# A change to a kernel

A Trainium2 kernel in Tile for eight cores. Each change is traced through the code before it is run; then its result is given, and at the end why.

## The reference

~~~python
import numpy as np
import jax
import jax.numpy as jnp
def _softmax(x, axis=-1):
    return jax.nn.softmax(x, axis=axis)
def _gelu(x):
    return jax.nn.gelu(x, approximate=True)
def _silu(x):
    return jax.nn.silu(x)
def _sigmoid(x):
    return jax.nn.sigmoid(x)
def _layernorm(x, axis=-1, eps=1e-05):
    m = jnp.mean(x, axis=axis, keepdims=True)
    v = jnp.var(x, axis=axis, keepdims=True)
    return (x - m) / jnp.sqrt(v + eps)
def _scatter_add(tgt, idx, src, axis=0):
    return tgt.at[idx].add(src)
def _segment_sum(src, seg, n):
    return jax.ops.segment_sum(src, seg, n)
kernel_name = 'mk_prb_d1_jaxref_r8_dca872'
def setup_float32(seed: int=0):
    np.random.seed(seed)
    _w = jnp.asarray
    def _L0_attn_setup():
        import jax, jax.numpy as jnp
        import numpy as np
        EMB = 128
        HEADS = 16
        HEAD_SIZE = EMB // HEADS
        B, T = (2, 256)
        key = jax.random.key(0)
        k1, k2, k3 = jax.random.split(key, 3)
        x = jax.random.normal(k1, (B, T, EMB), dtype=jnp.float32)
        w_qkv = jax.random.normal(k2, (EMB, 3 * EMB), dtype=jnp.float32) * EMB ** (-0.5)
        w_proj = jax.random.normal(k3, (EMB, EMB), dtype=jnp.float32) * EMB ** (-0.5)
        b_proj = jnp.zeros((EMB,), dtype=jnp.float32)
        return {'x': x, 'w_qkv': w_qkv, 'w_proj': w_proj, 'b_proj': b_proj}
    _L0_attn_in = _L0_attn_setup()
    def _L0_ffn_setup():
        import jax, jax.numpy as jnp
        import numpy as np
        HIDDEN = 128
        INTER = 512
        N_EXPERTS = 8
        TOP_K = 2
        INIT_STD = 0.02
        key = jax.random.key(0)
        ks = jax.random.split(key, 6)
        x = jax.random.normal(ks[0], (2, 128, HIDDEN), dtype=jnp.float32)
        Wg = jax.random.normal(ks[1], (N_EXPERTS, HIDDEN), dtype=jnp.float32) * INIT_STD
        W1 = jax.random.normal(ks[2], (N_EXPERTS, HIDDEN, INTER), dtype=jnp.float32) * INIT_STD
        b1 = jnp.zeros((N_EXPERTS, INTER), dtype=jnp.float32)
        W2 = jax.random.normal(ks[3], (N_EXPERTS, INTER, HIDDEN), dtype=jnp.float32) * INIT_STD
        b2 = jnp.zeros((N_EXPERTS, HIDDEN), dtype=jnp.float32)
        return {'x': x, 'Wg': Wg, 'W1': W1, 'b1': b1, 'W2': W2, 'b2': b2}
    _L0_ffn_in = _L0_ffn_setup()
    _d = {'L0_attn_x': _L0_attn_in['x'], 'L0_attn_w_qkv': _L0_attn_in['w_qkv'], 'L0_attn_w_proj': _L0_attn_in['w_proj'], 'L0_attn_b_proj': _L0_attn_in['b_proj'], 'L0_ffn_Wg': _L0_ffn_in['Wg'], 'L0_ffn_W1': _L0_ffn_in['W1'], 'L0_ffn_b1': _L0_ffn_in['b1'], 'L0_ffn_W2': _L0_ffn_in['W2'], 'L0_ffn_b2': _L0_ffn_in['b2']}
    _x0 = _d['L0_attn_x']
    _d['L0_attn_x'] = jax.random.normal(jax.random.fold_in(jax.random.key(0), 1), (4, 1024, 128), dtype=_x0.dtype)
    del _x0
    return _d
def reference_float32(L0_attn_x, L0_attn_w_qkv, L0_attn_w_proj, L0_attn_b_proj, L0_ffn_Wg, L0_ffn_W1, L0_ffn_b1, L0_ffn_W2, L0_ffn_b2):
    def _L0_attn_ref(x, w_qkv, w_proj, b_proj):
        import jax, jax.numpy as jnp
        import numpy as np
        EMB = 128
        HEADS = 16
        HEAD_SIZE = EMB // HEADS
        B, T = (2, 256)
        Bb, Tt, C = x.shape
        qkv = x @ w_qkv
        q, k, v = jnp.split(qkv, 3, axis=-1)
        q = q.reshape(Bb, Tt, HEADS, HEAD_SIZE).transpose(0, 2, 1, 3)
        k = k.reshape(Bb, Tt, HEADS, HEAD_SIZE).transpose(0, 2, 1, 3)
        v = v.reshape(Bb, Tt, HEADS, HEAD_SIZE).transpose(0, 2, 1, 3)
        scale = HEAD_SIZE ** (-0.5)
        wei = jnp.einsum('bhqd,bhkd->bhqk', q, k) * scale
        causal = jnp.tril(jnp.ones((Tt, Tt), dtype=bool))
        wei = jnp.where(causal, wei, -jnp.inf)
        wei = jax.nn.softmax(wei, axis=-1)
        out = jnp.einsum('bhqk,bhkd->bhqd', wei, v)
        out = out.transpose(0, 2, 1, 3).reshape(Bb, Tt, C)
        out = out @ w_proj + b_proj
        return out
    def _L0_ffn_ref(x, Wg, W1, b1, W2, b2):
        import jax, jax.numpy as jnp
        import numpy as np
        HIDDEN = 128
        INTER = 512
        N_EXPERTS = 8
        TOP_K = 2
        INIT_STD = 0.02
        orig_shape = x.shape
        xt = x.reshape(-1, HIDDEN)
        T = xt.shape[0]
        logits = xt @ Wg.T
        topk_logits, topk_idx = jax.lax.top_k(logits, TOP_K)
        w = jax.nn.softmax(topk_logits, axis=-1)
        rows = jnp.arange(T)[:, None]
        gates = jnp.zeros((T, N_EXPERTS), xt.dtype).at[rows, topk_idx].add(w)
        h = jnp.einsum('th,ehi->tei', xt, W1) + b1
        h = jax.nn.gelu(h, approximate=False)
        o = jnp.einsum('tei,eih->teh', h, W2) + b2
        y = jnp.einsum('te,teh->th', gates, o)
        return y.reshape(orig_shape)
    x = L0_attn_x
    xn = _layernorm(x, axis=-1)
    x = x + _L0_attn_ref(xn, L0_attn_w_qkv, L0_attn_w_proj, L0_attn_b_proj) + _L0_ffn_ref(xn, L0_ffn_Wg, L0_ffn_W1, L0_ffn_b1, L0_ffn_W2, L0_ffn_b2)
    return x
_drawn_inputs = setup_float32
def setup_float32(seed=0):
    import zlib
    import numpy as np
    out = dict(_drawn_inputs(seed))
    spreads = {'L0_attn_b_proj': (0.0, 0.1), 'L0_ffn_b1': (0.0, 0.483), 'L0_ffn_b2': (0.0, 0.1)}
    factors = {}
    for name, (base, spread) in spreads.items():
        noise = np.random.default_rng([zlib.crc32(name.encode()), seed]).standard_normal(out[name].shape)
        drawn = base * np.exp(spread * noise) if base else spread * noise
        out[name] = jnp.asarray(drawn.astype(out[name].dtype))
    for name, factor in factors.items():
        out[name] = (out[name] * factor).astype(out[name].dtype)
    return out
def setup_inputs():
    return {k: jnp.asarray(v).astype(jnp.bfloat16) for k, v in setup_float32(0).items()}
def reference(**inputs):
    out = reference_float32(**{k: v.astype(jnp.float32) for k, v in inputs.items()})
    return jax.tree.map(lambda v: v.astype(jnp.bfloat16), out)
~~~

## The kernel

This version passes the check below. Parts that the changes do not touch are left out, as marked.

~~~python
import contextlib
import concourse.bass as bass
import concourse.tile as tile
from concourse import mybir
from concourse.masks import make_identity
BF = mybir.dt.bfloat16
F32 = mybir.dt.float32
I32 = mybir.dt.int32
ACTF = mybir.ActivationFunctionType
ALU = mybir.AluOpType
ET = mybir.EngineType
AX = mybir.AxisListType
PSUM = bass.MemoryType.PSUM
SCALE = 8 ** -0.5
BOUND = 70.0
CAP = 192
FILL = (4, 3, 2, 2, 2, 2, 2, 2, 2, 1, 0, 0, 0, 0, 0, 0, 0, 0, 0)
def input_shard_spec():
    return {"L0_attn_x": (("core_a", "core_b"), None, None)}
def kernel(tc, ins, outs):
    nc = tc.nc
    x = ins["L0_attn_x"]
    wqkv, wproj, bproj = ins["L0_attn_w_qkv"], ins["L0_attn_w_proj"], ins["L0_attn_b_proj"]
    Wg, W1, b1, W2, b2 = (ins["L0_ffn_" + k] for k in ("Wg", "W1", "b1", "W2", "b2"))
    out = outs[0]
    with contextlib.ExitStack() as st:
        cst = st.enter_context(tc.tile_pool(name="cst", bufs=1))
        pp = st.enter_context(tc.tile_pool(name="pp", bufs=3))
        sm = st.enter_context(tc.tile_pool(name="sm", bufs=2))
        psS = st.enter_context(tc.tile_pool(name="psS", bufs=3, space=PSUM))
        psA = st.enter_context(tc.tile_pool(name="psA", bufs=1, space=PSUM))
        def misc(shape, dt, name):
            return psA.tile(shape, dt, name=name, tag="misc")
        xin = cst.tile([128, 8, 128], BF, name="xin")
        xv = x[0].rearrange("(g j p) c -> g p j c", g=2, j=4)
        nc.sync.dma_start(out=xin[:, 0:2, :], in_=xv[0, :, 0:2, :])
        nc.scalar.dma_start(out=xin[:, 2:4, :], in_=xv[0, :, 2:4, :])
        wq = cst.tile([128, 384], BF, name="wq")
        nc.sync.dma_start(out=wq[:], in_=wqkv[:, :])
        nc.scalar.dma_start(out=xin[:, 4:8, :], in_=xv[1])
        wg = cst.tile([8, 128], BF, name="wg")
        nc.sync.dma_start(out=wg[:], in_=Wg[:, :])
        wp = cst.tile([128, 128], BF, name="wp")
        wpv = wproj.rearrange("(i jh r) c -> jh i r c", i=4, jh=2)
        for jh in range(2):
            nc.sync.dma_start(out=wp[64 * jh:64 * jh + 64, :], in_=wpv[jh])
        b2p = cst.tile([9, 128], BF, name="b2p")
        nc.sync.dma_start(out=b2p[0:8, :], in_=b2[:, :])
        nc.sync.dma_start(out=b2p[8:9, :], in_=bproj[:].unsqueeze(0))
        par_sp = nc.sync.partition_id() % 2
        xo = cst.tile([128, 4, 128], BF, name="xo")
        xov = x[0].rearrange("(c p two) d -> two p c d", p=128, two=2)
        nc.sync.dma_start(out=xo[:], in_=xov[bass.ds(par_sp, 1), :, :, :].squeeze(0))
        b1s = cst.tile([8, 512], BF, name="b1s")
        nc.sync.dma_start(out=b1s[:], in_=b1[:, :])
        w1 = cst.tile([128, 8, 512], BF, name="w1")
        w2 = cst.tile([128, 8, 4, 128], BF, name="w2")
        w1l = cst.tile([128, 8, 512], BF, name="w1l")
        for g in range(2):
            nc.sync.dma_start(out=w1[:, 4 * g:4 * g + 4, :], in_=W1[4 * g:4 * g + 4].rearrange("e h i -> h e i"))
            nc.sync.dma_start(out=w1l[:, 4 * g:4 * g + 4, :], in_=W1[4 * g:4 * g + 4, 127, :].unsqueeze(0).broadcast_to([128, 4, 512]))
        for g in range(2):
            nc.sync.dma_start(out=w2[:, 4 * g:4 * g + 4], in_=W2[4 * g:4 * g + 4].rearrange("e (k p) h -> p e k h", p=128))
        w1f = cst.tile([128, 8, 512], BF, name="w1f")
        regs = {}
        warm = cst.tile([128, 512], BF, name="warm")
        epst = cst.tile([128, 1], F32, name="epst")
        dmy = cst.tile([128, 1], F32, name="dmy")
        iot = cst.tile([128, 258], F32, name="iot")
        nc.gpsimd.iota(iot[:], pattern=[[1, 258]], base=0, channel_multiplier=-1, allow_small_or_imprecise_dtypes=True)
        ident = cst.tile([128, 128], BF, name="ident")
        msk = cst.tile([128, 64], BF, name="msk")
        ut = cst.tile([128, 128], BF, name="ut")
        def first():
            nc.vector.memset(warm[:], 0.0)
            regs["t"] = nc.tensor.partition_id() % 2
            wps = psA.tile([128, 512], F32, name="wps", tag="acc")
            for k in range(9):
                nc.tensor.matmul(wps[:], lhsT=warm[:, 0:128], rhs=warm[:], start=True, stop=True)
            nc.vector.memset(epst[:], 1e-5)
            nc.vector.memset(dmy[:], 0.0)
            regs["v"] = nc.vector.partition_id() % 2
            nc.vector.tensor_scalar(out=ident[:], in0=iot[:, 0:128], scalar1=0.0, scalar2=None, op0=ALU.is_equal)
            nc.vector.tensor_scalar(out=msk[:], in0=iot[:, 0:130].rearrange("p (q two) -> p two q", two=2)[:, bass.ds(regs["v"], 1), 0:64].squeeze(1),
                                    scalar1=0.0, scalar2=None, op0=ALU.is_ge)
            nc.vector.tensor_scalar(out=ut[:], in0=iot[:, 0:128], scalar1=0.0, scalar2=None, op0=ALU.is_ge)
        cm = cst.tile([128, 4, 4, 4, 8], BF, name="cm")
        nc.gpsimd.memset(cm[:].bitcast(F32), 0.0)
        for j in range(4):
            nc.gpsimd.memset(cm[:, j, :, j, :], 1.0)
        vz = cst.tile([128, 8, 8, 4, 16], BF, name="vz")
        def vz_fill(g):
            nc.gpsimd.memset(vz[:, 4 * g:4 * g + 4].bitcast(F32), 0.0)
            for kb in range(4 * g, 4 * g + 4):
                nc.gpsimd.memset(vz[:, kb, :, 1:3, 8:16], 1.0)
        wv = cst.tile([128, 8, 2, 8], BF, name="wv")
        for jl in range(2):
            nc.gpsimd.tensor_copy(out=wv[:, :, 1 - jl, :], in_=wq[:, 256:384].rearrange("c (a jl d) -> c a jl d", jl=2, d=8)[:, :, jl, :])
        vz_fill(0)
        ioe = cst.tile([128, 8], F32, name="ioe")
        nc.gpsimd.iota(ioe[:], pattern=[[1, 8]], base=0, channel_multiplier=0, allow_small_or_imprecise_dtypes=True)
        iop = cst.tile([128, 1], F32, name="iop")
        nc.gpsimd.iota(iop[:], pattern=[[1, 1]], base=0, channel_multiplier=1, allow_small_or_imprecise_dtypes=True)
        blk = cst.tile([128, 16], BF, name="blk")
# ... lines 105 to 108 left out
        ios = cst.tile([128, CAP, 8], BF, name="ios")
        nc.gpsimd.iota(ios[:], pattern=[[1, CAP], [0, 8]], base=0, channel_multiplier=0, allow_small_or_imprecise_dtypes=True)
        ones = cst.tile([128, 128], BF, name="ones")
        nc.gpsimd.memset(ones[:], 1.0)
        iop2 = cst.tile([128, 1], F32, name="iop2")
# ... lines 114 to 117 left out
        wz = cst.tile([128, 4, 128], BF, name="wz")
        def make_wz():
            nc.vector.tensor_tensor(out=wz[:], in0=cm[:].rearrange("p j a b d -> p j (a b d)"),
                                    in1=wq[:, 0:128].unsqueeze(1).broadcast_to([128, 4, 128]), op=ALU.mult)
        stt = cst.tile([128, 8, 6], F32, name="stt")
        mv = cst.tile([128, 8, 2], F32, name="mv")
        rs = cst.tile([128, 8], F32, name="rs")
        nb = cst.tile([128, 8], F32, name="nb")
        xn = cst.tile([128, 8, 128], BF, name="xn")
        xnT = cst.tile([128, 2, 512], BF, name="xnT")
        kT = cst.tile([128, 1024], BF, name="kT")
        qz = cst.tile([128, 4, 512], BF, name="qz")
        MAGIC = float(0x5f3759df - 0x400000)
        def ln_stats(*js):
            for j in js:
                nc.vector.bn_stats(out=stt[:, j, :], in_=xin[:, j, :])
            for j in js:
                nc.vector.bn_aggr(out=mv[:, j, :], in_=stt[:, j, :])
        def ln_norm_first():
            sd = sm.tile([128, 4], F32, name="sd")
            nc.scalar.activation(out=sd[:], in_=mv[:, 0:4, 1], func=ACTF.Sqrt, bias=epst[:, 0:1])
            ln_stats(4)
            nc.vector.reciprocal(out=rs[:, 0:4], in_=sd[:])
            nc.vector.scalar_tensor_tensor(out=nb[:, 0:4], in0=mv[:, 0:4, 0], scalar=-1.0, in1=rs[:, 0:4], op0=ALU.mult, op1=ALU.mult)
            for j in (0, 2, 3):
                nc.vector.tensor_scalar(out=xn[:, j, :], in0=xin[:, j, :], scalar1=mv[:, j, 0:1], scalar2=rs[:, j:j + 1],
                                        op0=ALU.subtract, op1=ALU.mult)
            nc.scalar.activation(out=xn[:, 1, :], in_=xin[:, 1, :], func=ACTF.Identity, scale=rs[:, 1:2], bias=nb[:, 1:2])
            nc.scalar.activation(out=dmy[:], in_=dmy[:], func=ACTF.Exp)
        w4 = cst.tile([128, 4], F32, name="w4")
        si = cst.tile([128, 4], I32, name="si")
        y0 = cst.tile([128, 4], F32, name="y0")
        ya = cst.tile([128, 4], F32, name="ya")
        t4 = cst.tile([128, 4], F32, name="t4")
        def ln_seed():
            nc.vector.tensor_scalar(out=w4[:], in0=mv[:, 4:8, 1], scalar1=1e-5, scalar2=0.5, op0=ALU.add, op1=ALU.mult)
            nc.vector.tensor_scalar(out=si[:], in0=w4[:].bitcast(I32), scalar1=1, scalar2=None, op0=ALU.logical_shift_right)
            nc.vector.tensor_scalar(out=y0[:].bitcast(I32), in0=si[:], scalar1=-1.0, scalar2=MAGIC, op0=ALU.mult, op1=ALU.add)
        def ln_newton(it):
            y, o = (y0[:], ya[:]) if it == 0 else (ya[:], rs[:, 4:8])
            nc.vector.tensor_tensor(out=t4[:], in0=y, in1=y, op=ALU.mult)
            nc.vector.tensor_tensor(out=t4[:], in0=t4[:], in1=w4[:], op=ALU.mult)
            nc.vector.scalar_tensor_tensor(out=o, in0=t4[:], scalar=1.5, in1=y, op0=ALU.subtract, op1=ALU.mult)
        def ln_norm():
            for j in range(4, 8):
                nc.vector.tensor_scalar(out=xn[:, j, :], in0=xin[:, j, :], scalar1=mv[:, j, 0:1], scalar2=rs[:, j:j + 1],
                                        op0=ALU.subtract, op1=ALU.mult)
        def xn_transpose(g):
            tp = misc([128, 512], BF, "tp")
            for j in range(4):
                nc.tensor.transpose(tp[:, 128 * j:128 * j + 128], xn[:, 4 * g + j, :], ident[:])
            return tp
        def xn_evac(g, tp):
            nc.vector.tensor_copy(out=xnT[:, g], in_=tp[:])
        def all_cols(g):
            return xnT[:, g]
        def own_cols(g, par):
            return xnT[:, g].rearrange("c (n two) -> c two n", two=2)[:, bass.ds(par, 1)].squeeze(1)
        def qk(g):
            pk = [psS.tile([128, 2, 512], F32, name="pk", tag="S") for u in range(2)]
            keep_warm(pk[1][:, 0, :], 3)
            nc.tensor.matmul(pk[0][:, 0, :], lhsT=wq[:, 128:256], rhs=all_cols(g), start=True, stop=True)
            for j in range(4):
                nc.tensor.matmul(pk[j // 2][:, 1, 256 * (j % 2):256 * (j % 2) + 256], lhsT=wz[:, j, :], rhs=own_cols(g, regs["t"]), start=True, stop=True)
            return pk
        def qk_evac(g, pk):
            o = 512 * g
            nc.vector.tensor_copy(out=kT[:, o:o + 512], in_=pk[0][:, 0, :])
            for u in range(2):
                nc.scalar.copy(out=qz[:, 2 * u:2 * u + 2, 256 * g:256 * g + 256], in_=pk[u][:, 1, :].rearrange("p (j n) -> p j n", j=2))
        def k_late():
            pk = misc([128, 512], F32, "pkl")
            nc.tensor.matmul(pk[:], lhsT=wq[:, 128:256], rhs=all_cols(1), start=True, stop=True)
            nc.vector.tensor_copy(out=kT[:, 512:1024], in_=pk[:])
        def q_late(u):
            pk = misc([128, 2, 256], F32, "pkq")
            for j in range(2):
                nc.tensor.matmul(pk[:, j, :], lhsT=wz[:, 2 * u + j, :], rhs=own_cols(1, regs["t"]), start=True, stop=True)
            nc.vector.tensor_copy(out=qz[:, 2 * u:2 * u + 2, 256:512], in_=pk[:])
        def vv(g):
            o = 512 * g
            pv = misc([128, 4, 128], F32, "pv")
            for k in range(4):
                nc.tensor.matmul(pv[:, k, :], lhsT=all_cols(g)[:, 128 * k:128 * k + 128], rhs=wv[:].rearrange("c a s d -> c (a s d)"), start=True, stop=True)
            nc.vector.tensor_copy(out=vz[:, 4 * g:4 * g + 4, :, 1:3, 0:8].rearrange("p k a s d -> p (k a) s d"),
                                  in_=pv[:].rearrange("p k (a s d) -> p (k a) s d", s=2, d=8))
        xq = cst.tile([128, 512], BF, name="xq")
        gt = cst.tile([128, 4, 9], F32, name="gt")
        gT = cst.tile([9, 512], BF, name="gT")
        pm = cst.tile([128, 4, 8], BF, name="pm")
        sel = cst.tile([128, 4, 8], BF, name="sel")
        gb = cst.tile([128, 4, 9], BF, name="gb")
        cnt = cst.tile([1, 1], F32, name="cnt")
        D = [cst.tile([128, CAP, 8], BF, name="D%d" % c) for c in range(4)]
        xno = cst.tile([128, 4, 128], BF, name="xno")
        xg = cst.tile([128, 8, CAP], BF, name="xg")
        gbx = cst.tile([128, 8, 512], BF, name="gbx")
        grx = cst.tile([128, 4, 512], BF, name="grx")
        pT = cst.tile([8, 512], BF, name="pT")
        pb = cst.tile([128, 8, 512], BF, name="pb")
        pr = cst.tile([128, 4, 512], BF, name="pr")
        GT = cst.tile([128, 12, 512], BF, name="GT")
        osb = cst.tile([128, 12, 128], BF, name="osb")
        pdr = [nc.dram_tensor("slot_rows%d" % k, [8, 512], BF) for k in range(2)]
        unsafe = cst.tile([1, 1], I32, name="unsafe")
        wgT = cst.tile([128, 8], BF, name="wgT")
        lg = cst.tile([128, 4, 8], F32, name="lg")
        mx = cst.tile([128, 4, 8], F32, name="mx")
        mi = cst.tile([128, 4, 8], mybir.dt.uint32, name="mi")
        mif = cst.tile([128, 4, 2], F32, name="mif")
        dl = cst.tile([128, 4], F32, name="dl")
        ed = cst.tile([128, 4], F32, name="ed")
        wt = cst.tile([128, 4, 2], F32, name="wt")
        e1 = cst.tile([128, 4], F32, name="e1")
        oh = cst.tile([128, 2, 4, 8], F32, name="oh")
        og = cst.tile([128, 2, 4, 8], F32, name="og")
        pmf = cst.tile([128, 4, 8], F32, name="pmf")
        nc.gpsimd.memset(gt[:], 1.0)
        def make_wgT():
            tg = misc([128, 8], BF, "tg")
            nc.tensor.transpose(tg[:], wg[:], ident[0:8, 0:8])
            nc.vector.tensor_copy(out=wgT[:], in_=tg[:])
        def late_xn():
            tp = xn_transpose(1)
            xn_evac(1, tp)
        def own_chunk(c):
            return own_cols(c // 2, regs["t"])[:, 128 * (c % 2):128 * (c % 2) + 128]
        def logits():
            pg = misc([128, 4, 8], F32, "pg")
            for c in range(4):
                nc.tensor.matmul(pg[:, c, :], lhsT=own_chunk(c), rhs=wgT[:], start=True, stop=True)
            nc.vector.tensor_copy(out=lg[:], in_=pg[:])
        def top2():
            for c in range(4):
                nc.vector.max(out=mx[:, c, :], in_=lg[:, c, :])
            for c in range(4):
                nc.vector.max_index(out=mi[:, c, :], in_max=mx[:, c, :], in_values=lg[:, c, :])
            nc.vector.tensor_tensor(out=dl[:], in0=mx[:, :, 1], in1=mx[:, :, 0], op=ALU.subtract)
            nc.vector.tensor_copy(out=mif[:], in_=mi[:, :, 0:2])
            for k in range(2):
                nc.vector.tensor_tensor(out=oh[:, k], in0=ioe[:].unsqueeze(1).broadcast_to([128, 4, 8]),
                                        in1=mif[:, :, k].unsqueeze(2).broadcast_to([128, 4, 8]), op=ALU.is_equal)
            nc.vector.tensor_tensor(out=sel[:], in0=oh[:, 0], in1=oh[:, 1], op=ALU.add)
        def weights_exp():
            nc.scalar.activation(out=ed[:], in_=dl[:], func=ACTF.Exp)
        def weights(k):
            if k == 0:
                nc.vector.tensor_scalar(out=e1[:], in0=ed[:], scalar1=1.0, scalar2=None, op0=ALU.add)
            if k == 1:
                nc.vector.reciprocal(out=wt[:, :, 0], in_=e1[:])
            if k == 2:
                nc.vector.tensor_tensor(out=wt[:, :, 1], in0=wt[:, :, 0], in1=ed[:], op=ALU.mult)
            if k == 3:
                for v in range(2):
                    nc.vector.tensor_tensor(out=og[:, v], in0=oh[:, v], in1=wt[:, :, v].unsqueeze(2).broadcast_to([128, 4, 8]), op=ALU.mult)
            if k == 4:
                nc.vector.tensor_tensor(out=gt[:, :, 0:8], in0=og[:, 0], in1=og[:, 1], op=ALU.add)
            if k == 5:
                nc.vector.tensor_copy(out=gb[:], in_=gt[:])
        def gate_rows():
            tgt = misc([9, 512], BF, "tgt")
            for c in range(4):
                nc.tensor.transpose(tgt[:, 128 * c:128 * (c + 1)], gb[:, c, :], ident[:])
            nc.vector.tensor_copy(out=gT[:], in_=tgt[:])
            row_dma(pdr[1], gT[0:8, :], gbx, grx)
            nc.sync.dma_start(out=w1f[127:128, :, :], in_=b1[:, :].unsqueeze(0))
        def row_dma(dr, src, full, half):
            nc.sync.dma_start(out=dr[:, :], in_=src)
            nc.sync.dma_start(out=full[:], in_=dr[:, :].unsqueeze(0).broadcast_to([128, 8, 512]))
            prv = dr[:, :].rearrange("(u v) n -> v u n", v=2)
            for v in range(2):
                nc.sync.dma_start(out=half[64 * v:64 * v + 64], in_=prv[v].unsqueeze(0).broadcast_to([64, 4, 512]))
        def slots():
            pc = misc([128, 5, 8], F32, "pc")
            nc.tensor.matmul(pc[:, 0:4, :], lhsT=ut[:], rhs=sel[:], start=True, stop=False, skip_group_check=True)
            for c in range(4):
                nc.tensor.matmul(pc[:, c + 1:5, :], lhsT=ones[:], rhs=sel[:, c, :].unsqueeze(1).broadcast_to([128, 4 - c, 8]),
                                 start=False, stop=(c == 3), skip_group_check=True)
            nc.vector.tensor_tensor(out=pmf[:], in0=pc[:, 0:4, :], in1=sel[:], op=ALU.mult)
            nc.vector.tensor_reduce(out=cnt[:], in_=pc[0:1, 4, :], axis=AX.X, op=ALU.max)
            nc.vector.tensor_scalar(out=pm[:], in0=pmf[:], scalar1=-1.0, scalar2=250.0, op0=ALU.add, op1=ALU.min)
        def slot_rows():
            tpm = misc([8, 512], BF, "tpm")
            for c in range(4):
                nc.tensor.transpose(tpm[:, 128 * c:128 * (c + 1)], pm[:, c, :], ident[:])
            nc.vector.tensor_copy(out=pT[:], in_=tpm[:])
            row_dma(pdr[0], pT[:], pb, pr)
        def own_rows():
            txo = misc([128, 4, 128], BF, "txo")
            for c in range(4):
                nc.tensor.transpose(txo[:, c, :], own_chunk(c), ident[:])
            nc.vector.tensor_copy(out=xno[:], in_=txo[:])
            nc.vector.memset(xno[:, :, 127:128], 1.0)
        def make_D(c):
            nc.vector.tensor_tensor(out=D[c][:], in0=ios[:], in1=pm[:, c, :].unsqueeze(1).broadcast_to([128, CAP, 8]), op=ALU.is_equal)
        def dispatch_mm(b):
            if True:
                px = misc([128, 64, 8], F32, "px")
                for c in range(4):
                    nc.tensor.matmul(px[:], lhsT=xno[:, c, :], rhs=D[c][:, 64 * b:64 * b + 64, :], start=(c == 0), stop=(c == 3))
                nc.vector.tensor_copy(out=xg[:, :, 64 * b:64 * b + 64].rearrange("p e s -> p s e"), in_=px[:])
        def make_GT(k):
            src, ix = (pb[:, 4 * k:4 * k + 4], iop) if k < 2 else (pr[:], iop2)
            nc.vector.tensor_scalar(out=GT[:, 4 * k:4 * k + 4, :], in0=src, scalar1=ix[:, 0:1], scalar2=None, op0=ALU.is_equal)
        def gate_GT(k):
            src = gbx[:, 4 * k:4 * k + 4] if k < 2 else grx[:]
            nc.vector.tensor_tensor(out=GT[:, 4 * k:4 * k + 4, :], in0=GT[:, 4 * k:4 * k + 4, :], in1=src, op=ALU.mult)
        gel = [cst.tile([128, 4, CAP], BF, name="gel%d" % e) for e in range(8)]
        def up(e):
            ph = psS.tile([128, 2, 512], F32, name="ph", tag="S")
            for k in range(4):
                nc.tensor.matmul(ph[:, k // 2, CAP * (k % 2):CAP * (k % 2) + CAP], lhsT=w1f[:, e, 128 * k:128 * k + 128], rhs=xg[:, e, :], start=True, stop=True)
            return ph
        def gelu(e, ph):
            nc.scalar.activation(out=gel[e][:].rearrange("p (a b) s -> p a (b s)", b=2), in_=ph[:, 0:2, 0:2 * CAP], func=ACTF.Gelu)
        def down(q):
            po = misc([128, 4, 128], F32, "po")
            for a in range(4):
                t = 4 * q + a
                if t < 8:
                    for k in range(4):
                        nc.tensor.matmul(po[:, a, :], lhsT=gel[t][:, k, 0:128], rhs=w2[:, t, k, :], start=(k == 0), stop=(k == 3))
                else:
                    for v in range(2):
                        e = 2 * (t - 8) + v
                        for k in range(4):
                            nc.tensor.matmul(po[64 * v:64 * v + 64, a, :], lhsT=gel[e][:, k, 128:CAP], rhs=w2[:, e, k, :], start=(k == 0), stop=(k == 3),
                                             tile_position=(0, 64 * v))
            nc.vector.tensor_copy(out=osb[:, 4 * q:4 * q + 4, :], in_=po[:])
        am = cst.tile([128, 6], F32, name="am")
        qa = cst.tile([128, 512], BF, name="qa")
        kk = cst.tile([128, 1024], BF, name="kk")
        def guard_squares():
            for g in range(2):
                nc.gpsimd.tensor_tensor(out=kk[:, 512 * g:512 * g + 512], in0=kT[:, 512 * g:512 * g + 512], in1=kT[:, 512 * g:512 * g + 512], op=ALU.mult)
            nc.gpsimd.tensor_tensor(out=qa[:], in0=qz[:, 0, :], in1=qz[:, 1, :], op=ALU.add)
            nc.gpsimd.tensor_tensor(out=qa[:], in0=qa[:], in1=qz[:, 2, :], op=ALU.add)
            nc.gpsimd.tensor_tensor(out=qa[:], in0=qa[:], in1=qz[:, 3, :], op=ALU.add)
            nc.gpsimd.tensor_tensor(out=qa[:], in0=qa[:], in1=qa[:], op=ALU.mult)
        def guard_max():
            for t, w in ((kk, 512), (qa, 256)):
                while w >= 64:
                    nc.vector.tensor_tensor(out=t[:, 0:w], in0=t[:, 0:w], in1=t[:, w:2 * w], op=ALU.max)
                    w //= 2
            nc.vector.tensor_reduce(out=am[:, 4:5], in_=kk[:, 0:64], axis=AX.X, op=ALU.max)
            nc.vector.tensor_reduce(out=am[:, 5:6], in_=qa[:, 0:64], axis=AX.X, op=ALU.max)
        def guard():
            qk1 = cst.tile([128, 1], BF, name="qk1")
            nc.vector.tensor_tensor(out=qk1[:], in0=am[:, 4:5], in1=am[:, 5:6], op=ALU.mult)
            ph = misc([1, 16], F32, "phb")
            nc.tensor.matmul(ph[:], lhsT=qk1[:], rhs=blk[:], start=True, stop=True)
            bm = cst.tile([1, 1], F32, name="bm")
            nc.vector.tensor_reduce(out=bm[:], in_=ph[:], axis=AX.X, op=ALU.max)
            ok = cst.tile([1, 2], F32, name="ok")
            nc.vector.tensor_scalar(out=ok[:, 0:1], in0=bm[:], scalar1=(BOUND / SCALE) ** 2 / 8 if BOUND > 0 else -1.0, scalar2=None, op0=ALU.is_le)
            nc.vector.tensor_scalar(out=ok[:, 1:2], in0=cnt[:], scalar1=CAP + 0.5, scalar2=None, op0=ALU.is_le)
            nc.vector.tensor_tensor(out=ok[:, 0:1], in0=ok[:, 0:1], in1=ok[:, 1:2], op=ALU.mult)
            nc.vector.tensor_scalar(out=unsafe[:], in0=ok[:, 0:1], scalar1=0.0, scalar2=None, op0=ALU.is_equal)
        SEG = [(0, 256), (256, 128), (384, 128)]
        def sets_of(sg):
            f = [([(j, k, 128 * k, 128) for k in range(4)], 512, None) for j in range(4)]
            if sg == 0:
                return [([(j, 3, 0, 64), (j, 1, 64, 192), (j, 0, 256, 256)], 512, "X") for j in range(4)] + [([(j, 2, 128 * j, 128) for j in range(4)], 512, "Y")]
            if sg == 1:
                return f + [([(2 * u + v, kb, 192 * v + col, w) for v in range(2) for (kb, col, w) in ((5, 0, 64), (4, 64, 128))], 384, "G") for u in range(2)]
            return f + [([(j, 7, 0, 64), (j, 6, 64, 128), (j, 4, 192, 128), (j, 5, 320, 128)], 448, "H") for j in range(4)]
        def keep_warm(dst, n):
            for k in range(n):
                nc.tensor.matmul(dst, lhsT=warm[:, 0:128], rhs=warm[:], start=True, stop=True, skip_group_check=True)
        def do_S(sg, s, nf):
            ps = [psS.tile([128, 2, 512], F32, name="ps", tag="S") for u in range(2)]
            keep_warm(ps[0][:, 0, :], nf)
            q1 = sum(SEG[sg])
            for j, kb, col, n in s[0]:
                for i in range(4):
                    nc.tensor.matmul(ps[i // 2][:, i % 2, col:col + n], lhsT=kT[32 * i:32 * i + 32, 128 * kb:128 * kb + 128],
                                     rhs=qz[32 * i:32 * i + 32, j, q1 - n:q1], start=True, stop=True)
            return ps
        def do_exp(sg, s, ps, mid=None):
            pt = pp.tile([128, 4, 512], BF, name="pt", tag="pt")
            w, kind = s[1:]
            for u in range(2):
                nc.scalar.activation(out=pt[:, 2 * u:2 * u + 2, 0:w], in_=ps[u][:, :, 0:w], func=ACTF.Exp, scale=SCALE)
                if u == 0 and mid is not None:
                    mid()
            return pt
        def do_mask(sg, s, pt):
            w, kind = s[1:]
            if kind in ("X", "H"):
                v = pt[:, :, 0:128].rearrange("p b (r q) -> p b r q", r=2)
                nc.vector.tensor_tensor(out=v, in0=v, in1=msk[:].unsqueeze(1).unsqueeze(1).broadcast_to([128, 4, 2, 64]), op=ALU.mult)
            if kind == "X":
                v = pt[:, :, 256:320]
                nc.vector.tensor_tensor(out=v, in0=v, in1=msk[:].unsqueeze(1).broadcast_to([128, 4, 64]), op=ALU.mult)
            if kind == "G":
                for r in range(2):
                    v = pt[:, :, 192 * r:192 * r + 128].rearrange("p b (r q) -> p b r q", r=2)
                    nc.vector.tensor_tensor(out=v, in0=v, in1=msk[:].unsqueeze(1).unsqueeze(1).broadcast_to([128, 4, 2, 64]), op=ALU.mult)
            if kind == "Y":
                v = pt[:].rearrange("p b (r q) -> p (b r) q", r=4)[:, :, 0:64]
                nc.vector.tensor_tensor(out=v, in0=v, in1=msk[:].unsqueeze(1).broadcast_to([128, 16, 64]), op=ALU.mult)
        started = set()
        def do_PV(sg, s, pt, acc):
            nq = SEG[sg][1]
            for j, kb, col, n in s[0]:
                jh, sl = j // 2, 1 - j % 2
                for i in range(4):
                    first = (sg, i) not in started
                    started.add((sg, i))
                    nc.tensor.matmul(acc[32 * i:32 * i + 32, nq * jh + nq - n:nq * jh + nq],
                                     lhsT=vz[:, kb, 2 * i + jh, 2 * sl:2 * sl + 2, :].rearrange("p s w -> p (s w)"),
                                     rhs=pt[:, i, col:col + n], start=first, stop=False, skip_group_check=True, tile_position=(0, 32 * i))
        oT = [cst.tile([128, 128], BF, name="oT%d" % c) for c in range(4)]
        def attn_out(sg, acc):
            nq = SEG[sg][1]
            ncq = nq // 128
            aS = sm.tile([128, 2, 2, 128], BF, name="aS")
            av = acc[:, 0:2 * nq].rearrange("p (jh cq q) -> p jh cq q", jh=2, q=128)
            if sg == 2:
                nc.vector.tensor_copy(out=aS[:, 0, 0:ncq], in_=av[:, 0])
                nc.scalar.copy(out=aS[:, 1, 0:ncq], in_=av[:, 1])
            else:
                nc.vector.tensor_copy(out=aS[:, :, 0:ncq], in_=av)
            return aS
        def attn_out2(sg, aS):
            ncq = SEG[sg][1] // 128
            tq = misc([128, 32, 16], BF, "tq") if sg < 2 else psS.tile([128, 32, 16], BF, name="tq2", tag="S")
# ... lines 445 to 449 left out
            rec = sm.tile([128, 32], F32, name="rec")
            nc.vector.reciprocal(out=rec[:, 0:n], in_=tq[:, 0:n, 8])
            on = sm.tile([128, 32, 8], BF, name="on")
            nc.vector.tensor_tensor(out=on[:, 0:n], in0=tq[:, 0:n, 0:8], in1=rec[:, 0:n].unsqueeze(2).broadcast_to([128, n, 8]), op=ALU.mult)
            return on
        def attn_out3(sg, on):
            ncq = SEG[sg][1] // 128
            to = misc([128, 2, 128], BF, "to") if sg < 2 else psS.tile([128, 2, 128], BF, name="to2", tag="S")
            for cq in range(ncq):
                nc.tensor.transpose(to[:, cq, :], on[:, 16 * cq:16 * cq + 16, :].rearrange("q a d -> q (a d)"), ident[:])
            for cq in range(ncq):
                nc.vector.tensor_copy(out=oT[SEG[sg][0] // 128 + cq][:], in_=to[:, cq, :])
        yb = cst.tile([128, 4, 128], BF, name="yb")
        def combine_pre(c):
            py = misc([128, 128], F32, "py")
            nc.tensor.matmul(py[:], lhsT=ident[:], rhs=xo[:, c, :], start=True, stop=False)
            nc.tensor.matmul(py[:], lhsT=gT[:, 128 * c:128 * c + 128], rhs=b2p[:], start=False, stop=False)
            for t in range(12):
                nc.tensor.matmul(py[:], lhsT=GT[:, t, 128 * c:128 * c + 128], rhs=osb[:, t, :], start=False, stop=False)
            return py
        def combine_post(c, py):
            nc.tensor.matmul(py[:], lhsT=oT[c][:], rhs=wp[:], start=False, stop=True)
            nc.vector.tensor_copy(out=yb[:, c, :], in_=py[:])
        def slow():
            nmask = cst.tile([128, 1024], F32, name="nmask")
            kq = cst.tile([128, 1024], F32, name="kq")
            ysl = cst.tile([128, 4, 128], F32, name="ysl")
            sS = cst.tile([128, 1024], F32, name="sS")
            pS = cst.tile([128, 1024], BF, name="pS")
            pTs = cst.tile([128, 8, 128], BF, name="pTs")
            s4 = cst.tile([128, 4], F32, name="s4")
            qa = cst.tile([128, 512], BF, name="qas")
            qc = cst.tile([128, 128], BF, name="qc")
            qh = cst.tile([128, 128], BF, name="qh")
            osl = cst.tile([128, 128], BF, name="osl")
            oTs = cst.tile([128, 128], BF, name="oTs")
            vs = cst.tile([128, 8, 16, 8], BF, name="vs")
            bs = cst.tile([128, 16], F32, name="bs")
            gsx = cst.tile([128, 4, 512], BF, name="gsx")
            b1f = cst.tile([128, 8, 4], F32, name="b1f")
# ... lines 490 to 508 left out
            gsl = cst.tile([128, 4, 8], F32, name="gsl")
            b1e = cst.tile([128, 4], F32, name="b1e")
            nc.vector.tensor_copy(out=gsl[:], in_=gt[:, :, 0:8])
            with tc.For_i(0, 8, 1) as e:
                nc.vector.tensor_copy(out=b1e[:], in_=b1f[:, bass.ds(e, 1), :].squeeze(1))
                w1e = w1[:, bass.ds(e, 1), :].squeeze(1)
                for hf in range(2):
                    ph = psS.tile([128, 2, 512], F32, name="phs", tag="S")
                    for q in range(2):
                        nc.tensor.matmul(ph[:, q, :], lhsT=w1e[:, 256 * hf + 128 * q:256 * hf + 128 * q + 128], rhs=xq[:], start=True, stop=True)
                        nc.scalar.activation(out=gsx[:, 2 * hf + q, :], in_=ph[:, q, :], func=ACTF.Gelu, bias=b1e[:, 2 * hf + q:2 * hf + q + 1])
                for c in range(4):
                    po = misc([128, 128], F32, "pos")
                    for ic in range(4):
                        nc.tensor.matmul(po[:], lhsT=gsx[:, ic, 128 * c:128 * c + 128], rhs=w2[:, bass.ds(e, 1), ic, :].squeeze(1), start=(ic == 0), stop=(ic == 3))
                    nc.vector.scalar_tensor_tensor(out=ysl[:, c, :], in0=po[:], scalar=gsl[:, c, bass.ds(e, 1)], in1=ysl[:, c, :], op0=ALU.mult, op1=ALU.add)
            with tc.For_i(0, 4, 1) as c:
                nc.vector.tensor_scalar(out=nmask[:], in0=kq[:], scalar1=0.0, scalar2=-1e30, op0=ALU.is_gt, op1=ALU.mult)
                nc.vector.tensor_scalar(out=kq[:], in0=kq[:], scalar1=-256.0, scalar2=None, op0=ALU.add)
                nc.vector.tensor_copy(out=qc[:], in_=qa[:, bass.ds(128 * c, 128)])
                with tc.For_i(0, 16, 1) as s:
                    nc.vector.tensor_scalar(out=qh[:], in0=qc[:], scalar1=bs[:, bass.ds(s, 1)], scalar2=None, op0=ALU.mult)
                    ps = psS.tile([128, 2, 512], F32, name="pss", tag="S")
                    for b in range(2):
                        nc.tensor.matmul(ps[:, b, :], lhsT=qh[:], rhs=kT[:, 512 * b:512 * b + 512], start=True, stop=True)
                    nc.vector.tensor_tensor(out=sS[:], in0=ps[:, 0:2, :].rearrange("p b w -> p (b w)"), in1=nmask[:], op=ALU.add)
                    nc.vector.tensor_reduce(out=s4[:, 0:1], in_=sS[:], axis=AX.X, op=ALU.max)
                    nc.vector.tensor_scalar(out=s4[:, 1:2], in0=s4[:, 0:1], scalar1=-SCALE, scalar2=None, op0=ALU.mult)
                    nc.scalar.activation(out=pS[:], in_=sS[:], func=ACTF.Exp, scale=SCALE, bias=s4[:, 1:2])
                    nc.vector.tensor_reduce(out=s4[:, 2:3], in_=pS[:], axis=AX.X, op=ALU.add)
                    nc.vector.reciprocal(out=s4[:, 3:4], in_=s4[:, 2:3])
                    tps = misc([128, 8, 128], BF, "tps")
                    for kb in range(8):
                        nc.tensor.transpose(tps[:, kb, :], pS[:, 128 * kb:128 * kb + 128], ident[:])
                    nc.vector.tensor_copy(out=pTs[:], in_=tps[:])
                    po = misc([128, 8], F32, "pos")
                    for kb in range(8):
                        nc.tensor.matmul(po[:], lhsT=pTs[:, kb, :], rhs=vs[:, kb, bass.ds(s, 1), :].squeeze(1), start=(kb == 0), stop=(kb == 7))
                    nc.vector.tensor_scalar(out=osl[:, bass.ds(8 * s, 8)], in0=po[:], scalar1=s4[:, 3:4], scalar2=None, op0=ALU.mult)
                tpo = misc([128, 128], BF, "tpo")
                nc.tensor.transpose(tpo[:], osl[:], ident[:])
                nc.vector.tensor_copy(out=oTs[:], in_=tpo[:])
                py = misc([128, 128], F32, "pys")
                nc.tensor.matmul(py[:], lhsT=ident[:], rhs=xo[:, bass.ds(c, 1), :].squeeze(1), start=True, stop=False)
                nc.tensor.matmul(py[:], lhsT=gT[:, bass.ds(128 * c, 128)], rhs=b2p[:], start=False, stop=False)
                nc.tensor.matmul(py[:], lhsT=oTs[:], rhs=wp[:], start=False, stop=True)
                yc = ysl[:, bass.ds(c, 1), :].squeeze(1)
                nc.vector.tensor_tensor(out=yc, in0=yc, in1=py[:], op=ALU.add)
# ... lines 557 to 562 left out
            for c in range(3):
                nc.vector.memset(oT[c][:], 0.0)
        todo = [(sg, s) for sg in range(3) for s in sets_of(sg)]
        firsts = [next(n for n, t in enumerate(todo) if t[0] == sg) for sg in range(3)]
        total = len(todo)
        ps_of, pt_of, acc_of = {}, {}, {}
        def S(n):
            ps_of[n] = do_S(*todo[n], FILL[n])
        def PV(n):
            sg, s = todo[n]
            if n in firsts:
                acc_of[sg] = psA.tile([128, 512], F32, name="acc", tag="acc")
            do_PV(sg, s, pt_of.pop(n), acc_of[sg])
        def step(n, pre=(), post=(), mid=None, nxt=True, late=False):
            sg, s = todo[n]
            pt_of[n] = do_exp(sg, s, ps_of.pop(n), mid)
            if n and n - 1 in pt_of:
                do_mask(*todo[n - 1], pt_of[n - 1])
            if n - 2 in pt_of and not late:
                PV(n - 2)
            for f in pre:
                f()
            if nxt and n + 1 < total:
                S(n + 1)
            if late:
                PV(n - 2)
            for f in post:
                f()
        def send(cc, every, sem, c):
            return cc.remote_dma_broadcast_einops(every[:].rearrange("p b t f -> p (b t) f"), yb[:, c, :], remote_sem=sem, repeat="R p f -> S p R f")
        def recv_store(cc, every, sem, inc, c):
            cc.wait_inc(sem, inc, acquire=[every[:]])
            nc.sync.dma_start(out=out[:, 256 * c:256 * c + 256, :].rearrange("b (p t) d -> p b (t d)", t=2),
                              in_=every[:].rearrange("p b t f -> p b (t f)"))
        P = lambda f, *a: (lambda: f(*a))
        hold = {}
        def out1(sg):
            hold["aS", sg] = attn_out(sg, acc_of[sg])
        def out2(sg):
            hold["on"] = attn_out2(sg, hold["aS", sg])
        def out3(sg):
            attn_out3(sg, hold["on"])
        with tc.manual_schedule(engines={ET.DVE, ET.PE, ET.Activation}):
# ... lines 606 to 621 left out
            ln_norm()
            vv(0)
            step(0)
            step(1, pre=[late_xn], post=[logits, top2])
            step(2, post=[slots])
            step(3, pre=[P(q_late, 0)], mid=weights_exp, post=[own_rows])
            step(4, pre=[slot_rows], post=[P(make_D, 0)])
            step(5, pre=[P(q_late, 1)], post=[P(weights, 0), P(make_D, 1), P(weights, 1)])
            step(6, pre=[k_late], post=[P(make_D, 2), P(weights, 2), P(out1, 0), P(weights, 3)])
            step(7, pre=[P(vv, 1)], post=[guard_squares, P(make_D, 3), P(weights, 4)], late=True)
            step(8, post=[P(weights, 5), P(dispatch_mm, 0)])
            step(9, pre=[gate_rows], post=[P(dispatch_mm, 1)])
            step(10, post=[P(dispatch_mm, 2)], nxt=False)
            phs = {e: up(e) for e in range(3)}
            do_mask(*todo[10], pt_of[10])
            PV(9)
            PV(10)
            out1(1)
            for e in range(8):
                gelu(e, phs.pop(e))
                if e + 3 < 8:
                    phs[e + 3] = up(e + 3)
                if e == 0:
                    out2(0)
                if e == 1:
                    out3(0)
                    out2(1)
                if e == 2:
                    out3(1)
                    guard_max()
                if e == 3:
                    guard()
                    make_GT(0)
                if e == 4:
                    down(0)
                    make_GT(1)
                if e == 6:
                    make_GT(2)
            down(1)
        flag = nc.values_load(unsafe[0:1, 0:1], min_val=0, max_val=1)
        with tc.If(flag != 0, preferred_fallthrough_block=False):
            slow()
        every = [cst.tile([128, 4, 2, 128], BF, name="every%d" % c) for c in range(4)]
        with tc.collective(replica_groups=[list(range(8))], shared_outs=[e[:] for e in every], sems=4) as cc:
            sems = cc.sems
            def finish(c, py):
                combine_post(c, py)
                inc = send(cc, every[c], sems[c], c)
                recv_store(cc, every[c], sems[c], inc, c)
            def chunk(c):
                finish(c, combine_pre(c))
            with tc.manual_schedule(engines={ET.DVE, ET.PE, ET.Activation}):
                S(11)
                step(11, pre=[P(down, 2), P(gate_GT, 0)])
                step(12, pre=[P(gate_GT, 1), P(gate_GT, 2)])
                step(13, pre=[P(chunk, 0)])
                step(14, pre=[P(chunk, 1)])
                step(15, pre=[P(chunk, 2)])
                step(16)
                step(17, pre=[lambda: hold.update(py=combine_pre(3))])
                step(18)
                PV(17)
                do_mask(*todo[18], pt_of[18])
                PV(18)
                out1(2)
                out2(2)
                out3(2)
                finish(3, hold["py"])
~~~

## The check

Each version is built for the chip and then run in the instruction-level simulator with its race detector on. The run must end, and the outputs must be finite and agree with the reference within bounds. A version can fail by a data race, a semaphore race, a deadlock, NaN or inf, wrong values, a read of memory that it has not written, or a refusal by the build. The simulator fills memory that was never written with NaN and refuses most reads of bytes that still belong to an earlier tile. Tile gives a tile its slot at its first write; tiles of one tag take their slots in the order in which the code first writes them, while other ready work may be reordered; a deadlock over slots is found when the kernel is built.

## Change 1, to the kernel above

~~~diff
--- before.py
+++ after.py
@@ -311,11 +311,10 @@
         def make_D(c):
             nc.vector.tensor_tensor(out=D[c][:], in0=ios[:], in1=pm[:, c, :].unsqueeze(1).broadcast_to([128, CAP, 8]), op=ALU.is_equal)
         def dispatch_mm(b):
-            if True:
-                px = misc([128, 64, 8], F32, "px")
-                for c in range(4):
-                    nc.tensor.matmul(px[:], lhsT=xno[:, c, :], rhs=D[c][:, 64 * b:64 * b + 64, :], start=(c == 0), stop=(c == 3))
-                nc.vector.tensor_copy(out=xg[:, :, 64 * b:64 * b + 64].rearrange("p e s -> p s e"), in_=px[:])
+            px = misc([128, 64, 8], F32, "px") if b < 2 else psS.tile([128, 64, 8], F32, name="px2", tag="S")
+            for c in range(4):
+                nc.tensor.matmul(px[:], lhsT=xno[:, c, :], rhs=D[c][:, 64 * b:64 * b + 64, :], start=(c == 0), stop=(c == 3))
+            nc.vector.tensor_copy(out=xg[:, :, 64 * b:64 * b + 64].rearrange("p e s -> p s e"), in_=px[:])
         def make_GT(k):
             src, ix = (pb[:, 4 * k:4 * k + 4], iop) if k < 2 else (pr[:], iop2)
             nc.vector.tensor_scalar(out=GT[:, 4 * k:4 * k + 4, :], in0=src, scalar1=ix[:, 0:1], scalar2=None, op0=ALU.is_equal)
@@ -628,36 +627,38 @@
             step(4, pre=[slot_rows], post=[P(make_D, 0)])
             step(5, pre=[P(q_late, 1)], post=[P(weights, 0), P(make_D, 1), P(weights, 1)])
             step(6, pre=[k_late], post=[P(make_D, 2), P(weights, 2), P(out1, 0), P(weights, 3)])
-            step(7, pre=[P(vv, 1)], post=[guard_squares, P(make_D, 3), P(weights, 4)], late=True)
+            step(7, post=[guard_squares, P(make_D, 3), P(weights, 4)], late=True)
             step(8, post=[P(weights, 5), P(dispatch_mm, 0)])
-            step(9, pre=[gate_rows], post=[P(dispatch_mm, 1)])
+            step(9, post=[P(dispatch_mm, 1), guard_max])
             step(10, post=[P(dispatch_mm, 2)], nxt=False)
-            phs = {e: up(e) for e in range(3)}
+            phs = {e: up(e) for e in range(2)}
+            vv(1)
             do_mask(*todo[10], pt_of[10])
-            PV(9)
-            PV(10)
-            out1(1)
+            guard()
+            phs[2] = up(2)
             for e in range(8):
                 gelu(e, phs.pop(e))
+                if e == 0:
+                    PV(9)
+                    PV(10)
+                    out1(1)
                 if e + 3 < 8:
                     phs[e + 3] = up(e + 3)
                 if e == 0:
+                    gate_rows()
+                if e == 1:
                     out2(0)
-                if e == 1:
+                if e == 2:
                     out3(0)
                     out2(1)
-                if e == 2:
+                if e == 3:
                     out3(1)
-                    guard_max()
-                if e == 3:
-                    guard()
                     make_GT(0)
                 if e == 4:
                     down(0)
                     make_GT(1)
-                if e == 6:
+                if e == 5:
                     make_GT(2)
-            down(1)
         flag = nc.values_load(unsafe[0:1, 0:1], min_val=0, max_val=1)
         with tc.If(flag != 0, preferred_fallthrough_block=False):
             slow()
@@ -672,12 +673,12 @@
                 finish(c, combine_pre(c))
             with tc.manual_schedule(engines={ET.DVE, ET.PE, ET.Activation}):
                 S(11)
-                step(11, pre=[P(down, 2), P(gate_GT, 0)])
-                step(12, pre=[P(gate_GT, 1), P(gate_GT, 2)])
-                step(13, pre=[P(chunk, 0)])
-                step(14, pre=[P(chunk, 1)])
-                step(15, pre=[P(chunk, 2)])
-                step(16)
+                step(11, pre=[P(down, 1), P(gate_GT, 0)])
+                step(12, pre=[P(down, 2), P(gate_GT, 1)])
+                step(13, pre=[P(gate_GT, 2)])
+                step(14, pre=[P(chunk, 0)])
+                step(15, pre=[P(chunk, 1)])
+                step(16, pre=[P(chunk, 2)])
                 step(17, pre=[lambda: hold.update(py=combine_pre(3))])
                 step(18)
                 PV(17)
~~~

### Trace

1. The diff, in order.
 - `dispatch_mm`: for b = 2 `px` moves from tag "misc" (psA, one slot) to tag "S" (psS, three slots).
 - Step 7 loses `vv(1)`, the writer of vz blocks 4-7. Step 9 loses `gate_rows` and gains `guard_max` after dispatch 1.
 - After step 10: two `up` calls, `vv(1)`, the mask of set 10, `guard()`, then `up(2)`.
 - In the gelu loop: `PV(9)`, `PV(10)`, `out1(1)` and `gate_rows()` go to e = 0; `out2`/`out3` shift one trip; `guard` leaves; `make_GT(2)` goes to e = 5; `down(1)` leaves.
 - Collective part: `down(1)` enters step 11, `down(2)` step 12; `gate_GT` and chunks 0-2 shift later.

2. Px in tag "S". A slot is [128,2,512] F32, that is 4096 bytes a partition, two banks; px2 is 64·8·4 = 2048 bytes, one bank. Can the order of slots lock? The tag's first writes run: ps(10) pair in step 9, px2 in step 10, then up(0), up(1), up(2). At px2 the ps(9) pair has been read by `do_exp` of step 9, and the ps(10) pair by `do_exp` of step 10, which precedes `post`. Of three slots, px2 holds one, and up(0), up(1) take the others once the exps finish. up(2) needs px2 released by its DVE copy to `xg`, which stands before every `up` in the code, and up(0) already needs that copy through `rhs=xg[:, e, :]`. up(3) follows gelu(0), which frees a slot; the last, up(7), follows gelu(4). No cycle. The matmul writes 64·8 = 512 fp32, one bank, as the Trainium skill's PSUM page requires.

3. `vv(1)` later: who reads vz blocks 4-7 first? Sets number 5 in segment 0 (0-4), 4 + 2 in segment 1 (5-10), 8 in segment 2 (11-18). Sets 5-8 use kb 0-3. Sets 9 and 10 use `((5, 0, 64), (4, 64, 128))`. Their PVs were at steps 11 and beyond in no version: `step` does `PV(n - 2)`, so step 10 reaches PV(8). PV(9) and PV(10) now follow gelu(0), after `vv(1)`. The reads therefore find values.

4. Misc slot. The order from step 9 on is px(1), pv of vv(1), phb, tgt of gate_rows, tq, to, tq, to, po of down(0). Each is copied or reduced by DVE before the next is written, and the copy stands in the same function. `attn_out2` is partly left out; its visible read of `tq` is the reciprocal and the multiply. px(2) is out of the chain. Nothing holds the slot across another first write.

5. Guard. `guard_max` in step 9 post reads `kk` and `qa`, written by `guard_squares` on gpsimd in step 7 post, after `k_late` (step 6) and `q_late` (steps 3, 5). `guard()` reads am[:, 4:6] and `cnt` from step 2. `unsafe` is still written before `values_load`. Only the position moved.

6. `down(1)`, `down(2)`, gates and chunks. down(1) needs gel[4..7], complete at loop end. `combine_pre(0)` at step 14 needs osb 0-11 (down 0 at e = 4, 1 at step 11, 2 at step 12) and GT gated in three parts at steps 11, 12, 13. All precede it. acc for segment 2 is first written at step 13's PV(11), and `out1(1)` has read segment 1's by then. `hold["aS", 0]` and `hold["aS", 1]` occupy the two `sm` buffers, with out2(0) at e = 1 and out2(1) at e = 2. `hold["on"]` is consumed by out3(0) before out2(1) replaces it.

7. `gate_rows` does more than gates. Its last line is `nc.sync.dma_start(out=w1f[127:128, :, :], in_=b1[:, :].unsqueeze(0))`. Who reads that row? `up(e)` uses `lhsT=w1f[:, e, 128 * k:128 * k + 128]` over all 128 partitions. The moving operand has a one in row 127: `nc.vector.memset(xno[:, :, 127:128], 1.0)`, carried through dispatch to `xg`. So row 127 of w1f supplies b1 to the up-projection; `gelu` in the fast path passes no bias.

8. Run the order by hand. Before the change, gate_rows stood in step 9, ahead of up(0), up(1), up(2). After it: up(0), up(1), up(2), then trip e = 0: gelu(0), PV(9), PV(10), out1(1), up(3), and only then gate_rows(). Trip e = 1: gelu(1), up(4). So up(0) to up(3) are traced before the b1 DMA; up(4) to up(7) after it. Tile derives dependencies from the order of the accesses, so for experts 0-3 the DMA becomes a write after read and must wait for their matmuls; it cannot supply their values. There is thus no race, but the old contents of row 127 are used.

9. What are those contents? The writer of the rest of w1f lies in left-out lines. The printed loads show `w1l` broadcasting row 127 of W1 to `[128, 4, 512]`, which suits a subtraction of w1l from w1: a normalised row sums to about zero, so the last feature can be folded away. Over all 128 partitions row 127 would become W1 − W1 = 0, and placing the b1 DMA late fits an overwrite of that row. Were the subtraction limited to 127 partitions, the row would be unwritten, and the read would give NaN or a refusal. The full-width broadcast makes the first reading likelier; the line itself is not visible.

10. Size with row 127 at zero. b1 has spread 0.483; h without bias has spread about 0.02·√128 ≈ 0.23. Experts 0-3 lose the larger part of their pre-activation. The down-projection has 512 terms with weights of 0.02, a factor of about 0.45, so a gelu error of about 0.3 becomes about 0.13 in an expert's output, before the gate weight. Against outputs of about unit size that is several percent for most tokens, since two of eight experts are chosen and half the experts are affected. The slow path does not rescue it, since `unsafe` tests only the attention bound and the capacity.

11. Weighing. Slots, vv, guard and combine close. The moved `gate_rows` carries the bias row past four of its eight readers on every schedule. The forecast is finite wrong values; the next possibility is an unwritten read, if the unseen subtraction skips partition 127.

Verdict before the run: it gives wrong values (chance of passing: 4 in 100).

### Result

The version gave wrong values.

~~~text
AssertionError: relative error 6.048566e-02 > 2e-2
assert 0.06048566422961031 < 0.02
~~~

## Trying a fix

Steps 7 and 8 found it: the relative error 6.048566e-02 against 2e-2 fits experts 0 to 3 reading row 127 of `w1f` before `gate_rows` puts `b1` there. A repair must issue that DMA before `up(0)`; step 9 is its proven place, after the likely writer of the other rows.

~~~diff
--- before.py
+++ after.py
@@ -281,4 +281,5 @@
             nc.vector.tensor_copy(out=gT[:], in_=tgt[:])
             row_dma(pdr[1], gT[0:8, :], gbx, grx)
+        def bias_row():
             nc.sync.dma_start(out=w1f[127:128, :, :], in_=b1[:, :].unsqueeze(0))
         def row_dma(dr, src, full, half):
@@ -630,5 +631,5 @@
             step(7, post=[guard_squares, P(make_D, 3), P(weights, 4)], late=True)
             step(8, post=[P(weights, 5), P(dispatch_mm, 0)])
-            step(9, post=[P(dispatch_mm, 1), guard_max])
+            step(9, pre=[bias_row], post=[P(dispatch_mm, 1), guard_max])
             step(10, post=[P(dispatch_mm, 2)], nxt=False)
             phs = {e: up(e) for e in range(2)}
~~~

The row DMA again precedes all eight `up` calls, so each expert gets its bias through the one in row 127 of `xg`. The DMA needs no PSUM slot and no new space, and it reads only `b1`. `gate_rows` keeps the gates, which are first read in `gate_GT` and `combine_pre`. What remains is a second fault in the moved `vv(1)`, guard or down calls that the large error hid; the trace closed those, so the weight is small. Chance of passing: 94 in 100.

The patched version passed the check.

The pass confirms that issuing the bias row before `up(0)` is enough; the patched version was not run on a chip. The patch cures the fault and gives up only the later place of that one DMA. Step 10's `pre` would also precede every `up`. The forecast's "first read in `gate_GT` and `combine_pre`" is false: `row_dma`, inside `gate_rows`, and then `slow` read `gT` earlier, though both after the copy that writes it.

## Why change 1 failed

An operand must be written, in program order, before its first reader; the rule comes from the code, since dependencies follow the order of the accesses. Before the change, the call of `gate_rows` in step 9 protected all eight experts. That the older row holds zeros is likely; its writer is left out. A chip running this program would compute the same wrong experts (not run).

The trace in hindsight. The forecast was right. Steps 7 and 8 decided it, by asking what else `gate_rows` writes and counting the `up` calls ahead of it. Step 1 is false in "`gate_GT` and chunks 0-2 shift later": `gate_GT(0)` stays in step 11 and `gate_GT(1)` in step 12; only `gate_GT(2)` moves, from step 12 to 13. Step 1 also lists `down(1)` under the gelu loop, but before the change that call stood after the loop, not in it. Step 6 has the right places. Step 9 rested on left-out lines and a guess that row 127 is zero; the finite result settles its other branch, NaN or a refused read, but not the exact contents. Step 10's "several percent" agrees with the result. Step 4's `attn_out2` is partly unseen. The patched version moved the row's DMA alone and passed, so the check found no second fault in the other moves.

To carry over. When a helper call is moved in a schedule, list every buffer it writes, not only the one it is named for, and check that each write still precedes its first reader in the code's order.
